# Reordered startup schedule for the first batch's attention, weight-building and residual stages, with the second-norm transpose split into a transpose stage and a copy stage

A Trainium2 kernel in raw Bass, reviewed for correctness before it was run.

## The reference

~~~python
import numpy as np
import jax
import jax.numpy as jnp
def _softmax(x, axis=-1):
    return jax.nn.softmax(x, axis=axis)
def _gelu(x):
    return jax.nn.gelu(x, approximate=True)
def _silu(x):
    return jax.nn.silu(x)
def _sigmoid(x):
    return jax.nn.sigmoid(x)
def _layernorm(x, axis=-1, eps=1e-05):
    m = jnp.mean(x, axis=axis, keepdims=True)
    v = jnp.var(x, axis=axis, keepdims=True)
    return (x - m) / jnp.sqrt(v + eps)
def _scatter_add(tgt, idx, src, axis=0):
    return tgt.at[idx].add(src)
def _segment_sum(src, seg, n):
    return jax.ops.segment_sum(src, seg, n)
kernel_name = 'mk_xattn_ffn_d1_seqx_r4_129f37'
def setup_inputs(seed: int=0):
    np.random.seed(seed)
    _w = jnp.asarray
    def _rec_inputs():
        import jax
        import jax.numpy as jnp
        _rk = jax.random.key(seed)
        x = 7.22e-05 + 1 * jax.random.normal(jax.random.fold_in(_rk, 1), (4, 512, 512), jnp.float32)
        _lenS = 512 - jax.random.randint(jax.random.fold_in(_rk, 7), (4,), 0, max(1, 512 // 4) + 1, jnp.int32)
        _lenS2 = 512 - jax.random.randint(jax.random.fold_in(_rk, 8), (4,), 0, max(1, 512 // 4) + 1, jnp.int32)
        _ctx_1024P = jax.random.normal(jax.random.fold_in(_rk, 11), (4, 16, 256), jnp.float32)
        _ctx_1024c = jax.random.dirichlet(jax.random.fold_in(_rk, 511), 0.3 * jnp.ones((16,), jnp.float32), (4, 512))
        _ctx_1024t = jnp.einsum('bsk,bkd->bsd', _ctx_1024c, _ctx_1024P)
        _ctx_1024t = _ctx_1024t * jax.lax.rsqrt(jnp.mean(jnp.square(_ctx_1024t)) + 1e-12) * 0.953939
        ctx_1024 = 2.81802e-05 + 1.00001 * (_ctx_1024t + 0.3 * jax.random.normal(jax.random.fold_in(_rk, 611), (4, 512, 256), jnp.float32))
        return (x, ctx_1024)
    x, ctx_1024 = _rec_inputs()
    def _L0_xattn_setup():
        import jax, jax.numpy as jnp
        import numpy as np
        key = jax.random.key(seed)
        ks = jax.random.split(key, 6)
        B, L, N, C, D = (8, 128, 512, 256, 128)
        return {'teacher_logits': jax.random.normal(ks[0], (B, L, N), dtype=jnp.float32), 'teacher_features': jax.random.normal(ks[1], (B, N, C), dtype=jnp.float32), 'Wq': jax.random.normal(ks[2], (D, C), dtype=jnp.float32) * (1.0 / np.sqrt(C)), 'bq': jnp.zeros((D,), dtype=jnp.float32), 'Wk': jax.random.normal(ks[3], (D, C), dtype=jnp.float32) * (1.0 / np.sqrt(C)), 'bk': jnp.zeros((D,), dtype=jnp.float32)}
    _L0_xattn_all = _L0_xattn_setup()
    _L0_xattn_in = {k: v for k, v in _L0_xattn_all.items() if k in ('Wq', 'bq', 'Wk', 'bk')}
    del _L0_xattn_all
    def _L0_ffn_setup():
        import jax, jax.numpy as jnp
        import numpy as np
        HIDDEN = 512
        INTER = 2048
        COMPRESSION = 128.9
        def _n_ctrl(out_size, in_size):
            return max(16, int(out_size * in_size / COMPRESSION))
        def _catmull_rom_grid(n_ctrl, n_samples):
            t = np.linspace(0.0, n_ctrl - 1.0, n_samples, dtype=np.float64)
            i = np.clip(np.floor(t).astype(np.int64), 0, n_ctrl - 2)
            f = (t - i).astype(np.float32)
            idx = np.stack([np.clip(i + k, 0, n_ctrl - 1) for k in (-1, 0, 1, 2)], axis=0)
            return (jnp.asarray(idx.astype(np.int32)), jnp.asarray(f))
        def spline_reconstruct(control_points, out_size, in_size):
            n = out_size * in_size
            idx, f = _catmull_rom_grid(control_points.shape[0], n)
            p0, p1, p2, p3 = (control_points[idx[0]], control_points[idx[1]], control_points[idx[2]], control_points[idx[3]])
            f2 = f * f
            f3 = f2 * f
            w = 0.5 * (2.0 * p1 + (p2 - p0) * f + (2.0 * p0 - 5.0 * p1 + 4.0 * p2 - p3) * f2 + (3.0 * p1 - p0 - 3.0 * p2 + p3) * f3)
            return w.reshape(out_size, in_size)
        key = jax.random.key(seed)
        k0, k1, k2, k3 = jax.random.split(key, 4)
        hidden_states = jax.random.normal(k0, (4, 512, HIDDEN), dtype=jnp.float32)
        gate_cp = jax.random.normal(k1, (_n_ctrl(INTER, HIDDEN),), dtype=jnp.float32) * 0.02
        up_cp = jax.random.normal(k2, (_n_ctrl(INTER, HIDDEN),), dtype=jnp.float32) * 0.02
        down_cp = jax.random.normal(k3, (_n_ctrl(HIDDEN, INTER),), dtype=jnp.float32) * 0.02
        return {'hidden_states': hidden_states, 'gate_cp': gate_cp, 'up_cp': up_cp, 'down_cp': down_cp}
    _L0_ffn_all = _L0_ffn_setup()
    _L0_ffn_in = {k: v for k, v in _L0_ffn_all.items() if k in ('gate_cp', 'up_cp', 'down_cp')}
    del _L0_ffn_all
    return {'x': x, 'ctx_1024': ctx_1024, 'L0_xattn_Wq': _L0_xattn_in['Wq'], 'L0_xattn_bq': _L0_xattn_in['bq'], 'L0_xattn_Wk': _L0_xattn_in['Wk'], 'L0_xattn_bk': _L0_xattn_in['bk'], 'L0_ffn_gate_cp': _L0_ffn_in['gate_cp'], 'L0_ffn_up_cp': _L0_ffn_in['up_cp'], 'L0_ffn_down_cp': _L0_ffn_in['down_cp']}
def reference(x, ctx_1024, L0_xattn_Wq, L0_xattn_bq, L0_xattn_Wk, L0_xattn_bk, L0_ffn_gate_cp, L0_ffn_up_cp, L0_ffn_down_cp):
    import jax
    import jax.numpy as jnp
    def _L0_xattn_ref(teacher_logits, teacher_features, Wq, bq, Wk, bk):
        import jax, jax.numpy as jnp
        import numpy as np
        query = jnp.einsum('bnc,dc->bnd', teacher_features, Wq) + bq
        key = jnp.einsum('bnc,dc->bnd', teacher_features, Wk) + bk
        energy = jnp.einsum('bnd,bmd->bnm', query, key)
        attention = jax.nn.softmax(energy, axis=-1)
        x_m = jnp.einsum('bln,bmn->blm', teacher_logits, attention)
        return x_m
    def _L0_ffn_ref(hidden_states, gate_cp, up_cp, down_cp):
        import jax, jax.numpy as jnp
        import numpy as np
        HIDDEN = 512
        INTER = 2048
        COMPRESSION = 128.9
        def _n_ctrl(out_size, in_size):
            return max(16, int(out_size * in_size / COMPRESSION))
        def _catmull_rom_grid(n_ctrl, n_samples):
            t = np.linspace(0.0, n_ctrl - 1.0, n_samples, dtype=np.float64)
            i = np.clip(np.floor(t).astype(np.int64), 0, n_ctrl - 2)
            f = (t - i).astype(np.float32)
            idx = np.stack([np.clip(i + k, 0, n_ctrl - 1) for k in (-1, 0, 1, 2)], axis=0)
            return (jnp.asarray(idx.astype(np.int32)), jnp.asarray(f))
        def spline_reconstruct(control_points, out_size, in_size):
            n = out_size * in_size
            idx, f = _catmull_rom_grid(control_points.shape[0], n)
            p0, p1, p2, p3 = (control_points[idx[0]], control_points[idx[1]], control_points[idx[2]], control_points[idx[3]])
            f2 = f * f
            f3 = f2 * f
            w = 0.5 * (2.0 * p1 + (p2 - p0) * f + (2.0 * p0 - 5.0 * p1 + 4.0 * p2 - p3) * f2 + (3.0 * p1 - p0 - 3.0 * p2 + p3) * f3)
            return w.reshape(out_size, in_size)
        gate_w = spline_reconstruct(gate_cp, INTER, HIDDEN)
        up_w = spline_reconstruct(up_cp, INTER, HIDDEN)
        down_w = spline_reconstruct(down_cp, HIDDEN, INTER)
        gate = jnp.einsum('bsh,ih->bsi', hidden_states, gate_w)
        up = jnp.einsum('bsh,ih->bsi', hidden_states, up_w)
        inter = jax.nn.silu(gate) * up
        return jnp.einsum('bsi,hi->bsh', inter, down_w)
    x = x + _L0_xattn_ref(_layernorm(x, axis=-1), ctx_1024, L0_xattn_Wq, L0_xattn_bq, L0_xattn_Wk, L0_xattn_bk)
    x = x + _L0_ffn_ref(_layernorm(x, axis=-1), L0_ffn_gate_cp, L0_ffn_up_cp, L0_ffn_down_cp)
    return x
_drawn_inputs = setup_inputs
def setup_inputs(seed=0):
    import zlib
    import numpy as np
    out = dict(_drawn_inputs(seed))
    spreads = {'L0_xattn_bq': (0.0, 0.1), 'L0_xattn_bk': (0.0, 0.1)}
    factors = {}
    for name, (base, spread) in spreads.items():
        noise = np.random.default_rng([zlib.crc32(name.encode()), seed]).standard_normal(out[name].shape)
        drawn = base * np.exp(spread * noise) if base else spread * noise
        out[name] = jnp.asarray(drawn.astype(out[name].dtype))
    for name, factor in factors.items():
        out[name] = (out[name] * factor).astype(out[name].dtype)
    return out
~~~

## The kernel before

This version passed the check below.

Parts that the change does not touch are left out, as marked.

~~~python
import numpy as np
import concourse.bass as bass
from concourse import mybir
from contextlib import ExitStack
BF16 = mybir.dt.np(mybir.dt.bfloat16)
B, TOK, HID, CTX, DK, INTER = 4, 512, 512, 256, 128, 2048
NCTRL = int(INTER * HID / 128.9)
STEP = (NCTRL - 1) / (INTER * HID - 1)
PERIOD = 1 / STEP
P = 128
NT = HID // P
CLS = 4
MT = INTER // P
G_NODES = 4 * CLS + 1
G_FN = 2 * G_NODES
G_K = 3 * G_FN
WIN = 4
D_NODES = 16
D_FN = 2 * D_NODES
D_CELLS = WIN * (D_NODES - 1)
LAG = 3
CHUNKS = 3 * 4
HALF = 64
WIDTH = PERIOD / 4
S2, S3 = 256.0, 2048.0
EPS = 1e-5
# ... lines 27 to 70 left out
def constants():
# ... lines 72 to 78 left out
    c["g_basis"] = np.tile(u.transpose(1, 0, 2)[:, :, None], (1, 1, 3, 1)).reshape(P, CLS * G_K).astype(np.float32)
# ... lines 80 to 97 left out
    c["g_pick"] = np.tile(pick.reshape(32, CLS * 2 * P), (4, 1)).astype(BF16)
# ... lines 99 to 105 left out
    c["d_coef"] = coef.reshape(P, NT * WIN * D_NODES * 8).astype(np.float32)
    basis, spread = np.zeros((P, MT, D_FN)), np.zeros((HALF, MT, P))
    left, right = dn[:, :-1].ravel(), dn[:, 1:].ravel()
    row0 = hidden * (INTER * STEP)
# ... lines 110 to 114 left out
    for m in range(MT):
        basis[:, m], k = basis_at(tiles[m].astype(float), dn[m // CLS])
        k = k + (m // CLS) * (D_NODES - 1)
        spread[k, m, np.arange(P)] = 0.5 / S2
        r2[:, m], r3[:, m] = cell_residual(tiles[m][:, None], left[k][:, None], right[k][:, None], place[k])
    c["d_basis"] = basis.reshape(P, MT * D_FN).astype(np.float32)
    c["d_spread"] = np.tile(spread.reshape(HALF, INTER), (2, 1)).astype(BF16)
# ... lines 122 to 125 left out
def xattn_spline_ffn_kernel(nc: bass.Bass, d, out: bass.AP):
    f32, f32r, bf16, fp16 = mybir.dt.float32, mybir.dt.float32r, mybir.dt.bfloat16, mybir.dt.float16
    ALU, ACT, AX = mybir.AluOpType, mybir.ActivationFunctionType, mybir.AxisListType
    ctx = ExitStack()
    with ctx:
        def sb(name, shape, dt, stack=ctx):
            return stack.enter_context(nc.sbuf_tensor(name, shape, dt))
        def sem(name):
            return ctx.enter_context(nc.semaphore(name))
# ... lines 135 to 164 left out
        nmr1 = sb("nmr1", [P, NT], f32)
        xn2, xn2T, xn2r, xm = xT, prob, xh, qk
        prep = ExitStack()
        coef = sb("coef", [P, MT, G_NODES, 2, 4], f32, prep)
# ... lines 169 to 179 left out
        knots = sb("knots", [P, 5, HID], f32, prep)
        spread = sb("spread", [P, MT, P], bf16, prep)
        prep.close()
        d_r = sb("d_r", [P, MT, HID], f32r)
# ... lines 184 to 200 left out
                dst = gu_v[k // 4][:, 4 * g:4 * g + 4].rearrange("p m i -> p (m i)")
            else:
                tiles, fn, copies, low = NT, D_FN, 4, 3
                cf, pt = d_coef[:, g], down_pt[:, g]
                dst = d_v[:, g]
            nodes = tiles * fn // 2
            pr = prod[:, slot, 0:nodes * 8]
            val = fval[:, slot, 0:tiles * fn]
            st = stack[:, slot, 0:tiles * copies * fn]
            return dict(nodes=nodes, low=low, coef=cf, points=pt.broadcast_to([P, nodes, 2, 4]), prod=pr, sums=val, dst=dst,
                        val=val.rearrange("p (m f) -> p m f", m=tiles), copies=copies, width=copies * fn,
                        stack=st, parts=st.rearrange("p (m k f) -> p m k f", m=tiles, k=copies))
        bank = [ctx.enter_context(nc.psum_tensor(f"bank{n}", [P, 512], f32)) for n in range(8)]
        gbank, ubank, obank = bank[0:2], bank[2:4], bank[0:4]
        zgbank, zdbank = bank[4], [bank[5], bank[4], bank[5], bank[4]]
        abank = bank[6:8]
        names = """wqk_in bqk_in ident_in basis_in ctx_in x_in xt_in win_in r_in node_in upnode_in dnode_in dbasis_in knot_in
            rd0_in rd1_in rd2_in out_stored
            consts_set win_hi win_split jump_sums jump_k2 jump_c jump_d jump_hi jump_split res_mm res_mul res_done
            tap_mul tap_sum stack_hi stack_done stack_mm stack_out du_hi du_done
            qk_mm qk_done energy_mm max_done exp_done rinv_done prob_done pT_mm ph_done pl_done
            stats1 mv1_done ve1_done rstd1_done nmr_done xh_done xsplit_done xm_mm xm_scaled x1_added
            stats2 mv2_done ve2_done rstd2_done xn2_done xn2T_mm xn2t_copied xn2r_done
            x1_kept zg_mm zg_hi zg_done g_mm u_mm silu_done mult_done ih_done il_done zd_mm zd_hi zd_done
            out_mm out_added"""
        s = {n: sem(n) for n in names.split()}
        def attention_only(st):
            chunks, residuals = iter(range(CHUNKS + 2)), iter(range(2 * CLS + MT))
            def coefficients(count=1):
                for _ in range(count):
                    k = next(chunks)
                    if k < CHUNKS:
                        st.tap_products(k)
                    if 1 <= k <= CHUNKS:
                        st.tap_sums(k - 1)
                    if k >= 2:
                        st.stack_parts(k - 2)
            def residual(count=1):
                for _ in range(count):
                    r = next(residuals)
                    st.residual(r)
                    if r + 2 < 2 * CLS + MT:
                        st.spread(r + 2)
            st.split_windows()
            st.qk(0)
            st.spread(0)
            st.spread(1)
            st.energy(0, 0)
            st.energy(0, 1)
            st.softmax(0, 0)
            st.softmax(0, 1)
            st.energy(0, 2)
            residual()
            st.energy(0, 3)
            st.softmax(0, 2)
            st.softmax(0, 3)
            coefficients()
            residual()
            st.scale(0)
            for t in range(NT):
                st.prob_t(0, t)
                residual()
                coefficients()
                st.split_prob(0, t)
            st.jump_inputs()
            st.split_x(0)
            st.jumps()
            for t in range(2):
                st.xm(0, t)
                residual()
                coefficients()
            st.stats(0)
            coefficients()
            st.mean_shift(0)
            for t in range(NT):
                st.add_xm(0, t)
                if t + 2 < NT:
                    st.xm(0, t + 2)
                residual()
                coefficients()
                residual()
            st.down_factors()
            for t in range(NT):
                st.norm_t(0, t)
                residual(2)
                if t < 2:
                    coefficients()
        def ffn(st, b, a=None):
            st.project(b)
            if a is not None:
                st.qk(a)
            for m in range(MT):
                st.gate_up(b, m)
                if m >= LAG:
                    st.down_basis(b, m - LAG)
                    if (m - LAG) % CLS == CLS - 1:
                        st.down_split(b, (m - LAG) // CLS)
                if a is not None:
                    if m == 1:
                        st.energy(a, 0)
                        st.energy(a, 1)
                        st.softmax(a, 0)
                        st.softmax(a, 1)
                    if m == 2:
                        st.energy(a, 2)
                        st.energy(a, 3)
                        st.softmax(a, 2)
                        st.softmax(a, 3)
                    if m == 5:
                        st.scale(a)
                    if 8 <= m < 8 + NT:
                        st.prob_t(a, m - 8)
                        st.split_prob(a, m - 8)
            if a is not None:
                st.split_x(a)
            st.down(b, 0, range(MT - LAG))
            for m in range(MT - LAG, MT):
                st.down_basis(b, m)
            st.down_split(b, WIN - 1)
            st.down(b, 0, range(MT - LAG, MT))
            st.down(b, 1, range(MT))
            if a is not None:
                st.stats(a)
            st.down_tail(b, 0)
            if a is not None:
                st.mean_shift(a)
                for t in range(NT):
                    st.xm(a, t)
                    st.add_xm(a, t)
            st.down_tail(b, 1)
            st.down(b, 2, range(MT))
            st.down_tail(b, 2)
            if a is not None:
                for t in range(NT):
                    st.norm_t(a, t)
            st.down(b, 3, range(MT))
            st.down_tail(b, 3)
        def program(eng, st):
            attention_only(st)
            with eng.Fori(0, B - 1) as b:
                ffn(st, b, b + 1)
            ffn(st, B - 1)
        block = ctx.enter_context(nc.Block())
        @block.sync
        def _(sp):
            def load(dst, name, signal):
                sp.dma_start(dst, d[name]).then_inc(s[signal], 16)
            load(wqk[:, 0], "wqT", "wqk_in")
            load(wqk[:, 1], "wkT", "wqk_in")
            sp.dma_start(ctxT[:], d["ctxT"][0]).then_inc(s["ctx_in"], 16)
            load(bqk[:, 0:1], "bq", "bqk_in")
            load(bqk[:, 1:2], "bk", "bqk_in")
            for n, name in enumerate(("g_win", "g_win", "u_win", "u_win")):
                load(win[32 * n:32 * n + 32, :], name, "win_in")
            load(pick[:].rearrange("p a k n -> p (a k n)"), "g_pick", "win_in")
            load(g_winlow[:], "g_winlow", "win_in")
            load(r2g, "g_r2", "r_in")
            load(r3g, "g_r3", "r_in")
            load(coef[:].rearrange("p m n v t -> p (m n v t)"), "g_coef", "node_in")
            load(gate_pt[:].rearrange("p m n v t -> p (m n v t)"), "g_node", "node_in")
            load(ident[:], "ident", "ident_in")
            load(up_pt[:].rearrange("p m n v t -> p (m n v t)"), "u_node", "upnode_in")
            sp.dma_start(xT[:], d["xT"][0]).then_inc(s["xt_in"], 16)
            sp.dma_start(x[:], d["x"][0]).then_inc(s["x_in"], 16)
            load(d_coef[:].rearrange("p m n v t -> p (m n v t)"), "d_coef", "dnode_in")
            load(down_pt[:].rearrange("p m n v t -> p (m n v t)"), "d_node", "dnode_in")
            load(knots[:].rearrange("p w n -> p (w n)"), "d_knot", "knot_in")
            load(spread[:].rearrange("p m n -> p (m n)"), "d_spread", "knot_in")
            load(basis_f[:].rearrange("p m n -> p (m n)"), "d_basis", "dbasis_in")
            load(g_basis[:].rearrange("p a n -> p (a n)"), "g_basis", "basis_in")
            load(g_low[:], "g_low", "basis_in")
            load(d_low[:], "d_low", "basis_in")
            def quarter(slot, q):
                for n in range(2):
                    sp.dma_start(rd[slot][n], d[f"d_r{n + 2}"][q]).then_inc(s[f"rd{slot}_in"], 16)
            sp.wait_ge(s["res_mul"], 4 * CLS)
            quarter(0, 0)
# ... lines 378 to 402 left out
        def _(act):
            class Stages:
# ... lines 405 to 427 left out
                def scale(b):
                    pass
                def spread(r):
                    pass
                def residual(r):
                    pass
                def prob_t(b, t):
                    pass
                def split_prob(b, t):
                    act.wait_ge(s["pT_mm"], NT * b + t + 1)
                    nc.scalar.activation(ph[:, t], abank[t % 2][:], ACT.Copy).then_inc(s["ph_done"], 1)
                def split_x(b):
                    pass
                def tap_products(k):
                    pass
                def tap_sums(k):
                    c = chunk(k)
                    act.wait_ge(s["tap_sum"], k + 1)
                    if k >= 2:
                        act.wait_ge(s["stack_mm"], k - 1)
                    for n in range(c["low"]):
                        last = nc.scalar.activation(c["parts"][:, :, n].bitcast(f32r), c["val"], ACT.Copy)
                    last.then_inc(s["stack_hi"], 1)
                def stack_parts(k):
                    dst = chunk(k)["dst"]
                    act.wait_ge(s["stack_mm"], k + 1)
                    nc.scalar.activation(dst, bank[4 + k % 2][0:dst.shape[0], :], ACT.Copy).then_inc(s["stack_out"], 1)
                def jump_inputs():
                    act.wait_ge(s["knot_in"], 32)
                    nc.scalar.activation(knots[:, 2], knots[:, 2], ACT.Copy, scale=0.75).then_inc(s["jump_k2"], 1)
                def jumps():
                    for k in range(2):
                        act.wait_ge(s["jump_d"], k + 1)
                        nc.scalar.activation(jump[k], (ja, jb)[k], ACT.Copy).then_inc(s["jump_hi"], 1)
                def down_factors():
                    act.wait_ge(s["dbasis_in"], 16)
                    for k in (0, 1, 3):
                        last = nc.scalar.activation(d_u[:, :, k], basis_f[:], ACT.Copy)
                    last.then_inc(s["du_hi"], 1)
                def xm(b, t):
                    pass
                def add_xm(b, t):
                    act.wait_ge(s["xm_mm"], NT * b + t + 1)
                    if t == 0:
                        act.wait_ge(s["nmr_done"], b + 1)
                    if t >= 2:
                        act.wait_ge(s["x1_added"], NT * b + t - 1)
                    nc.scalar.activation(xm_[:, t % 2], abank[t % 2][:], ACT.Identity, bias=nmr1[:, t:t + 1],
                                         scale=rstd1[:, t:t + 1]).then_inc(s["xm_scaled"], 1)
                def norm_t(b, t):
                    act.wait_ge(s["xn2T_mm"], NT * b + t + 1)
                    nc.scalar.activation(xn2T[:, t], abank[t % 2][:], ACT.Copy).then_inc(s["xn2t_copied"], 1)
                def project(b):
                    act.wait_ge(s["zg_mm"], b + 1)
                    if isinstance(b, int) and b == 0 or not isinstance(b, int):
                        act.wait_ge(s["res_done"], 2 * CLS + MT)
                    nc.scalar.activation(zg, zgbank[0:G_K, :], ACT.Copy).then_inc(s["zg_hi"], 1)
                def gate_up(b, m):
                    act.wait_ge(s["g_mm"], MT * b + m + 1)
                    if m >= 3:
                        act.wait_ge(s["il_done"], MT * b + m - 2)
                    nc.scalar.activation(inter[:, m % 3], gbank[m % 2][:], ACT.Silu).then_inc(s["silu_done"], 1)
                def down_basis(b, m):
                    pass
                def down_split(b, w):
                    act.wait_ge(s["zd_mm"], MT * b + CLS * (w + 1))
                    nc.scalar.activation(zd[:, w], zdbank[w][:], ACT.Copy).then_inc(s["zd_hi"], 1)
                def down(b, t, tiles):
                    pass
                def down_tail(b, t):
                    pass
            qk_, xm_ = qk, xm
            program(act, Stages)
        @block.vector
        def _(dve):
            V = nc.vector
            class Stages:
                def split_windows():
                    V.memset(eps[:], EPS)
                    V.memset(ones[:], 1.0).then_inc(s["out_stored"], 1)
                    V.memset(neghalf[:], -0.5).then_inc(s["consts_set"], 1)
                    dve.wait_ge(s["win_hi"], 1)
                    V.scalar_tensor_tensor(win_hl, win_h, g_winlow[:], win, ALU.mult, ALU.add).then_inc(s["win_split"], 1)
                def qk(b):
                    pass
                def stats(b):
                    dve.wait_ge(s["x_in"], 16 * (b + 1))
                    for t in range(NT):
                        last = V.bn_stats(bst1[:, t], x[:, t])
                    last.then_inc(s["stats1"], 1)
                    dve.wait_ge(s["consts_set"], 1)
                    dve.wait_ge(s["stats1"], b + 1)
                    for t in range(NT):
                        last = V.bn_aggr(mv1[:, t], bst1[:, t])
# ... lines 522 to 530 left out
                def scale(b):
# ... lines 532 to 534 left out
                    for t in range(NT):
                        V.tensor_scalar(prob[:, t], prob[:, t], rinv[:, t:t + 1], None, ALU.mult).then_inc(s["prob_done"], 1)
                def spread(r):
                    pass
                def residual(r):
                    dve.wait_ge(s["res_mm"], r + 1)
                    if r == 0:
# ... lines 542 to 552 left out
                    for k, part in enumerate(parts):
                        V.tensor_tensor(prod2[:, r % 2, k], bank[2 * (r % 2) + k][:], part, ALU.mult).then_inc(s["res_mul"], 1)
                def prob_t(b, t):
                    pass
                def split_prob(b, t):
                    dve.wait_ge(s["ph_done"], NT * b + t + 1)
                    V.tensor_tensor(pl[:, t], abank[t % 2][:], ph[:, t].bitcast(f32), ALU.subtract).then_inc(s["pl_done"], 1)
                def split_x(b):
                    dve.wait_ge(s["xt_in"], 16 * (b + 1))
                    dve.wait_ge(s["u_mm"], MT * b)
# ... lines 563 to 566 left out
                    pass
                def tap_sums(k):
                    c = chunk(k)
                    dve.wait_ge(s["tap_mul"], k + 1)
                    if k >= 2:
                        dve.wait_ge(s["stack_done"], k - 1)
                    V.tensor_reduce(c["sums"], c["prod"].rearrange("p (n t) -> p n t", t=4), AX.X, ALU.add).then_inc(s["tap_sum"], 1)
                def stack_parts(k):
                    c = chunk(k)
                    dve.wait_ge(s["stack_hi"], k + 1)
                    V.tensor_tensor(c["parts"][:, :, c["low"]].bitcast(f32r), c["val"], c["parts"][:, :, 0], ALU.subtract).then_inc(s["stack_done"], 1)
                def jump_inputs():
                    pass
                def jumps():
                    dve.wait_ge(s["jump_sums"], 4)
                    V.scalar_tensor_tensor(ja, jb, 2.0, ja, ALU.mult, ALU.add).then_inc(s["jump_d"], 1)
                    V.scalar_tensor_tensor(knots[:, 0], knots[:, 1], -4.0, knots[:, 0], ALU.mult, ALU.add).then_inc(s["jump_c"], 1)
                    dve.wait_ge(s["jump_k2"], 1)
                    dve.wait_ge(s["jump_c"], 1)
                    dve.wait_ge(s["jump_d"], 1)
                    V.scalar_tensor_tensor(jb, knots[:, 0], S2 / S3, knots[:, 2], ALU.mult, ALU.add).then_inc(s["jump_d"], 1)
                    for k in range(2):
                        dve.wait_ge(s["jump_hi"], k + 1)
                        V.tensor_tensor(jump[k][HALF:P], (ja, jb)[k][HALF:P], jump[k][HALF:P], ALU.subtract).then_inc(s["jump_split"], 1)
                def down_factors():
                    dve.wait_ge(s["du_hi"], 1)
                    V.tensor_tensor(d_u[:, :, 2], basis_f[:], d_u[:, :, 0].bitcast(f32), ALU.subtract).then_inc(s["du_done"], 1)
                def xm(b, t):
                    pass
                def add_xm(b, t):
                    dve.wait_ge(s["xm_scaled"], NT * b + t + 1)
                    V.tensor_tensor(x[:, t], x[:, t], xm_[:, t % 2], ALU.add).then_inc(s["x1_added"], 1)
                    dve.wait_ge(s["x1_added"], NT * b + t + 1)
                    V.bn_stats(bst2[:, t], x[:, t]).then_inc(s["stats2"], 1)
                    dve.wait_ge(s["consts_set"], 1)
                    dve.wait_ge(s["stats2"], NT * b + t + 1)
                    V.bn_aggr(mv2[:, t], bst2[:, t]).then_inc(s["mv2_done"], 1)
                    if t:
                        normalise(b, t - 1)
                    if t == NT - 1:
                        normalise(b, t)
                def norm_t(b, t):
                    dve.wait_ge(s["xn2t_copied"], NT * b + t + 1)
                    V.tensor_copy(xn2r[:, t], xn2T[:, t]).then_inc(s["xn2r_done"], 1)
                def project(b):
                    dve.wait_ge(s["zg_hi"], b + 1)
                    dve.wait_ge(s["basis_in"], 3 * 16)
                    V.scalar_tensor_tensor(zg, zg.bitcast(f32), g_low[:], zgbank[0:G_K, :], ALU.mult, ALU.add).then_inc(s["zg_done"], 1)
                def gate_up(b, m):
                    dve.wait_ge(s["silu_done"], MT * b + m + 1)
                    dve.wait_ge(s["u_mm"], MT * b + m + 1)
                    V.tensor_tensor(inter[:, m % 3], inter[:, m % 3], ubank[m % 2][:], ALU.mult).then_inc(s["mult_done"], 1)
                    dve.wait_ge(s["mult_done"], MT * b + m + 1)
                    V.tensor_copy(ih[:, m], inter[:, m % 3]).then_inc(s["ih_done"], 1)
                def down_basis(b, m):
                    pass
                def down_split(b, w):
                    dve.wait_ge(s["zd_hi"], WIN * b + w + 1)
                    V.scalar_tensor_tensor(zd[:, w], zd[:, w].bitcast(f32), d_low[:], zdbank[w][:], ALU.mult, ALU.add).then_inc(s["zd_done"], 1)
                def down(b, t, tiles):
                    pass
                def down_tail(b, t):
                    dve.wait_ge(s["out_mm"], NT * b + t + 1)
                    dve.wait_ge(s["x1_kept"], b + 1)
                    V.tensor_tensor(xres[:, t], xres[:, t], obank[t][:], ALU.add).then_inc(s["out_added"], 1)
            def normalise(b, t):
                dve.wait_ge(s["rstd2_done"], NT * b + t + 1)
                V.tensor_scalar(xn2[:, t], x[:, t], mv2[:, t, 0:1], rstd2[:, t:t + 1], ALU.subtract, ALU.mult).then_inc(s["xn2_done"], 1)
            xm_ = xm
            program(dve, Stages)
        @block.gpsimd
        def _(pool):
            G = nc.gpsimd
            class Stages:
                def split_windows():
                    pass
                def qk(b):
                    pass
                def stats(b):
                    pool.wait_ge(s["consts_set"], 1)
                    pool.wait_ge(s["mv1_done"], b + 1)
                    G.tensor_tensor(ve1[:], mv1[:, :, 1], eps[:], ALU.add).then_inc(s["ve1_done"], 1)
                    pool.wait_ge(s["ve1_done"], b + 1)
                    G.tensor_tensor(rstd1[:], ve1[:], neghalf[:], ALU.pow).then_inc(s["rstd1_done"], 1)
                def energy(b, t):
                    pass
# ... lines 653 to 656 left out
                def scale(b):
                    pass
                def spread(r):
                    pass
                def residual(r):
                    pool.wait_ge(s["res_mul"], 2 * r + 2)
                    if r < 2 * CLS:
# ... lines 664 to 669 left out
                        if r == 2 * CLS + MT - 2:
                            pool.wait_ge(s["du_done"], 1)
                        dst = d_r[:, r - 2 * CLS]
                    G.tensor_tensor(dst, prod2[:, r % 2, 0], prod2[:, r % 2, 1], ALU.add).then_inc(s["res_done"], 1)
                def prob_t(b, t):
                    pass
                def split_prob(b, t):
                    pass
                def split_x(b):
                    pass
                def tap_products(k):
                    c = chunk(k)
                    if k in (0, 4, 8):
                        need, count = {0: ("node_in", 32), 4: ("upnode_in", 16), 8: ("dnode_in", 32)}[k]
                        pool.wait_ge(s[need], count)
                    if k >= 2:
                        pool.wait_ge(s["tap_sum"], k - 1)
                    G.tensor_tensor(c["prod"].rearrange("p (n v t) -> p n v t", v=2, t=4), c["coef"], c["points"], ALU.mult).then_inc(s["tap_mul"], 1)
                def tap_sums(k):
                    pass
                def stack_parts(k):
                    pass
                def jump_inputs():
                    pool.wait_ge(s["knot_in"], 32)
                    pool.wait_ge(s["win_split"], 1)
                    G.tensor_tensor(ja, knots[:, 0], knots[:, 4], ALU.subtract).then_inc(s["jump_sums"], 1)
                    G.tensor_tensor(jb, knots[:, 3], knots[:, 1], ALU.subtract).then_inc(s["jump_sums"], 1)
                    pool.wait_ge(s["jump_sums"], 2)
                    G.tensor_tensor(knots[:, 0], knots[:, 0], knots[:, 4], ALU.add).then_inc(s["jump_sums"], 1)
                    G.tensor_tensor(knots[:, 1], knots[:, 1], knots[:, 3], ALU.add).then_inc(s["jump_sums"], 1)
                def jumps():
                    pass
                def down_factors():
                    pass
                def xm(b, t):
                    pass
                def add_xm(b, t):
                    pool.wait_ge(s["mv2_done"], NT * b + t + 1)
                    G.tensor_tensor(ve2[:, t:t + 1], mv2[:, t, 1:2], eps[:, t:t + 1], ALU.add).then_inc(s["ve2_done"], 1)
                    pool.wait_ge(s["ve2_done"], NT * b + t + 1)
                    G.tensor_tensor(rstd2[:, t:t + 1], ve2[:, t:t + 1], neghalf[:, t:t + 1], ALU.pow).then_inc(s["rstd2_done"], 1)
                def norm_t(b, t):
                    pass
                def project(b):
                    pool.wait_ge(s["res_done"], 2 * CLS + MT)
                    pool.wait_ge(s["x1_added"], NT * (b + 1))
                    pool.wait_ge(s["out_stored"], 16 * NT * b + 1)
                    G.tensor_tensor(xres[:], x[:], ones[:].broadcast_to([P, NT, HID]), ALU.mult).then_inc(s["x1_kept"], 1)
                def gate_up(b, m):
                    pool.wait_ge(s["ih_done"], MT * b + m + 1)
                    if m >= 2:
                        pool.wait_ge(s["zd_mm"], MT * b + m - 1)
                    G.tensor_tensor(il[:, m % 2], inter[:, m % 3], ih[:, m].bitcast(f32), ALU.subtract).then_inc(s["il_done"], 1)
                def down_basis(b, m):
                    pass
                def down_split(b, w):
                    pass
                def down(b, t, tiles):
                    pass
                def down_tail(b, t):
                    pass
            program(pool, Stages)
        @block.tensor
        def _(pe):
            mm = nc.tensor.matmul
            class Stages:
                def split_windows():
                    pe.wait_ge(s["wqk_in"], 2 * 16)
                def qk(b):
                    pe.wait_ge(s["ctx_in"], 16 * (b + 1))
                    pe.wait_ge(s["xn2t_copied"], NT * b)
                    for n in range(2):
                        for c in range(CTX // P):
                            last = mm(abank[n][:], wqk[:, n, c], ctxT[:, c], start=c == 0, stop=c == CTX // P - 1)
                        last.then_inc(s["qk_mm"], 1)
                def stats(b):
                    pass
                def energy(b, t):
                    if t == 0:
                        pe.wait_ge(s["qk_done"], 2 * b + 2)
                    if t >= 2:
                        pe.wait_ge(s["exp_done"], NT * b + t - 1)
                    mm(abank[t % 2][:], qk_[:, 0, t * P:(t + 1) * P], qk_[:, 1], start=True, stop=True).then_inc(s["energy_mm"], 1)
# ... lines 753 to 756 left out
                def scale(b):
                    pass
                def residual(r):
                    pass
                def spread(r):
                    if r >= 2:
                        pe.wait_ge(s["res_mul"], 2 * (r - 1))
# ... lines 764 to 774 left out
                    last.then_inc(s["res_mm"], 1)
                def prob_t(b, t):
                    if t == 0:
                        pe.wait_ge(s["ident_in"], 16)
# ... lines 779 to 783 left out
                    last.then_inc(s["pT_mm"], 1)
                def split_prob(b, t):
                    pass
                def split_x(b):
                    pass
                def tap_products(k):
                    pass
                def tap_sums(k):
                    pass
                def stack_parts(k):
                    c = chunk(k)
                    if k == 0:
                        pe.wait_ge(s["ident_in"], 16)
                    pe.wait_ge(s["stack_done"], k + 1)
                    if k >= 2:
                        pe.wait_ge(s["stack_out"], k - 1)
                    for n in range(4):
                        last = nc.tensor.transpose(bank[4 + k % 2][0:c["width"], n * P:(n + 1) * P],
                                                   c["stack"][:, n * c["width"]:(n + 1) * c["width"]], ident[:])
                    last.then_inc(s["stack_mm"], 1)
                def jump_inputs():
                    pass
                def jumps():
                    pass
                def down_factors():
                    pass
                def xm(b, t):
                    if t == 0:
                        pe.wait_ge(s["xsplit_done"], b + 1)
                        pe.wait_ge(s["pl_done"], NT * (b + 1))
                    if t >= 2:
                        pe.wait_ge(s["xm_scaled"], NT * b + t - 1)
                    c = slice(t * P, (t + 1) * P)
                    for n in range(NT):
                        mm(abank[t % 2][:], xh[:, n, c], ph[:, n], start=n == 0, stop=False)
                        mm(abank[t % 2][:], xh[:, n, c], pl[:, n], start=False, stop=False)
                        last = mm(abank[t % 2][:], xl[:, n, c], ph[:, n], start=False, stop=n == NT - 1)
                    last.then_inc(s["xm_mm"], 1)
                def add_xm(b, t):
                    pass
                def norm_t(b, t):
                    if t == 0:
                        pe.wait_ge(s["xn2_done"], NT * (b + 1))
                        pe.wait_ge(s["xm_scaled"], NT * (b + 1))
                    if t >= 2:
                        pe.wait_ge(s["xn2t_copied"], NT * b + t - 1)
                    for l in range(NT):
                        last = nc.tensor.transpose(abank[t % 2][:, l * P:(l + 1) * P], xn2[:, l, t * P:(t + 1) * P], ident[:])
                    last.then_inc(s["xn2T_mm"], 1)
                def project(b):
                    pe.wait_ge(s["xn2t_copied"], NT * (b + 1))
                    pe.wait_ge(s["stack_out"], CHUNKS)
                    pe.wait_ge(s["basis_in"], 3 * 16)
                    for a in range(CLS):
                        last = mm(zgbank[0:G_K, :], g_basis[:, a], xn2T[:, a], start=a == 0, stop=a == CLS - 1)
                    last.then_inc(s["zg_mm"], 1)
                def gate_up(b, m):
                    w, a = m // CLS, m % CLS
                    if m == 0:
                        pe.wait_ge(s["zg_done"], b + 1)
                        pe.wait_ge(s["xn2r_done"], NT * (b + 1))
                        pe.wait_ge(s["res_done"], 2 * CLS + MT)
                    for n, (dst, read) in enumerate(((gbank, "silu_done"), (ubank, "mult_done"))):
                        if m >= 2:
                            pe.wait_ge(s[read], MT * b + m - 1)
                        mm(dst[m % 2][:], gu_r[n][:, a, w * P:(w + 1) * P], xn2r[:, a], start=True, stop=False)
                    for n, (dst, done) in enumerate(((gbank, "g_mm"), (ubank, "u_mm"))):
                        mm(dst[m % 2][:], gu_v[n][:, m], zg, start=False, stop=True).then_inc(s[done], 1)
                def down_basis(b, m):
                    w, a = m // CLS, m % CLS
                    if a == 0 and w >= 2:
                        pe.wait_ge(s["zd_done"], WIN * b + w - 1)
                    if m == 0:
                        pe.wait_ge(s["du_done"], 1)
                    pe.wait_ge(s["il_done"], MT * b + m + 1)
                    u = d_u[:, m].rearrange("p k f -> p (k f)")
                    mm(zdbank[w][:], u, ih[:, m], start=a == 0, stop=False)
                    mm(zdbank[w][:], u, il[:, m % 2], start=False, stop=a == CLS - 1).then_inc(s["zd_mm"], 1)
                def down_split(b, w):
                    pass
                def down(b, t, tiles):
                    if t == 0:
                        if tiles[0] == 0:
                            pe.wait_ge(s["silu_done"], MT * b + MT - 1)
                        pe.wait_ge(s["ih_done"], MT * b + tiles[-1] + 1)
                    if t == 1:
                        pe.wait_ge(s["mult_done"], MT * (b + 1))
                    for m in tiles:
                        mm(obank[t][:], ih[:, m, t * P:(t + 1) * P], d_r[:, m], start=m == 0, stop=False)
                def down_tail(b, t):
                    if t == 0:
# ... lines 875 to 877 left out
                    last.then_inc(s["out_mm"], 1)
            qk_, spread_ = qk, spread
            program(pe, Stages)
def kernel(x, ctx_1024, L0_xattn_Wq, L0_xattn_bq, L0_xattn_Wk, L0_xattn_bk, L0_ffn_gate_cp, L0_ffn_up_cp, L0_ffn_down_cp):
# ... lines 882 to 897 left out
    d = {k[3:]: nc.dram_tensor(k, v.shape, mybir.dt.from_np(v.dtype), kind="ExternalInput").ap() for k, v in arrays.items()}
    out = nc.dram_tensor("out", (B, NT, P, HID), mybir.dt.float32, kind="ExternalOutput").ap()
# ... lines 900 to 904 left out
~~~

## The change

The prologue `attention_only` is rearranged so that the engines wait less on one another while batch 0's attention overlaps the building of the spline weights. Coefficient chunks start earlier, the probability transposes run two ahead of their splits, and the down-projection jumps move behind the first `xm` tiles. `spread(8)` and `spread(9)` become explicit calls after the jumps. `norm_t` now holds only the PE transposes, and a new `cast_t` holds the ScalarE and VectorE copies, so transposes can run ahead of the copies. The FFN loop calls the two back to back and keeps its order.

~~~diff
--- before.py
+++ after.py
@@ -238,9 +238,9 @@
             def residual(count=1):
                 for _ in range(count):
                     r = next(residuals)
                     st.residual(r)
-                    if r + 2 < 2 * CLS + MT:
+                    if r + 2 < 2 * CLS or 2 * CLS <= r < 2 * CLS + MT - 2:
                         st.spread(r + 2)
             st.split_windows()
             st.qk(0)
             st.spread(0)
@@ -249,43 +249,59 @@
             st.energy(0, 1)
             st.softmax(0, 0)
             st.softmax(0, 1)
             st.energy(0, 2)
+            coefficients()
             residual()
             st.energy(0, 3)
             st.softmax(0, 2)
             st.softmax(0, 3)
             coefficients()
-            residual()
             st.scale(0)
+            st.prob_t(0, 0)
+            st.prob_t(0, 1)
+            residual(2)
+            coefficients()
             for t in range(NT):
-                st.prob_t(0, t)
+                st.split_prob(0, t)
+                if t + 2 < NT:
+                    st.prob_t(0, t + 2)
                 residual()
                 coefficients()
-                st.split_prob(0, t)
+            st.split_x(0)
+            st.xm(0, 0)
+            st.xm(0, 1)
             st.jump_inputs()
-            st.split_x(0)
-            st.jumps()
-            for t in range(2):
-                st.xm(0, t)
-                residual()
-                coefficients()
             st.stats(0)
             coefficients()
             st.mean_shift(0)
+            st.add_xm(0, 0)
+            st.xm(0, 2)
+            st.jumps()
+            residual()
+            coefficients()
+            st.spread(8)
+            st.spread(9)
+            st.add_xm(0, 1)
+            st.xm(0, 3)
+            residual(2)
+            coefficients()
+            st.add_xm(0, 2)
+            residual(2)
+            coefficients()
+            st.add_xm(0, 3)
+            residual(2)
+            coefficients()
+            st.down_factors()
+            st.norm_t(0, 0)
+            st.norm_t(0, 1)
+            residual(2)
+            coefficients(2)
             for t in range(NT):
-                st.add_xm(0, t)
+                st.cast_t(0, t)
                 if t + 2 < NT:
-                    st.xm(0, t + 2)
-                residual()
-                coefficients()
-                residual()
-            st.down_factors()
-            for t in range(NT):
-                st.norm_t(0, t)
+                    st.norm_t(0, t + 2)
                 residual(2)
-                if t < 2:
-                    coefficients()
         def ffn(st, b, a=None):
             st.project(b)
             if a is not None:
                 st.qk(a)
@@ -332,8 +348,9 @@
             st.down_tail(b, 2)
             if a is not None:
                 for t in range(NT):
                     st.norm_t(a, t)
+                    st.cast_t(a, t)
             st.down(b, 3, range(MT))
             st.down_tail(b, 3)
         def program(eng, st):
             attention_only(st)
@@ -473,11 +490,13 @@
                     if t >= 2:
                         act.wait_ge(s["x1_added"], NT * b + t - 1)
                     nc.scalar.activation(xm_[:, t % 2], abank[t % 2][:], ACT.Identity, bias=nmr1[:, t:t + 1],
                                          scale=rstd1[:, t:t + 1]).then_inc(s["xm_scaled"], 1)
-                def norm_t(b, t):
+                def cast_t(b, t):
                     act.wait_ge(s["xn2T_mm"], NT * b + t + 1)
                     nc.scalar.activation(xn2T[:, t], abank[t % 2][:], ACT.Copy).then_inc(s["xn2t_copied"], 1)
+                def norm_t(b, t):
+                    pass
                 def project(b):
                     act.wait_ge(s["zg_mm"], b + 1)
                     if isinstance(b, int) and b == 0 or not isinstance(b, int):
                         act.wait_ge(s["res_done"], 2 * CLS + MT)
@@ -604,11 +623,13 @@
                     if t:
                         normalise(b, t - 1)
                     if t == NT - 1:
                         normalise(b, t)
-                def norm_t(b, t):
+                def cast_t(b, t):
                     dve.wait_ge(s["xn2t_copied"], NT * b + t + 1)
                     V.tensor_copy(xn2r[:, t], xn2T[:, t]).then_inc(s["xn2r_done"], 1)
+                def norm_t(b, t):
+                    pass
                 def project(b):
                     dve.wait_ge(s["zg_hi"], b + 1)
                     dve.wait_ge(s["basis_in"], 3 * 16)
                     V.scalar_tensor_tensor(zg, zg.bitcast(f32), g_low[:], zgbank[0:G_K, :], ALU.mult, ALU.add).then_inc(s["zg_done"], 1)
@@ -707,8 +728,10 @@
                     pool.wait_ge(s["mv2_done"], NT * b + t + 1)
                     G.tensor_tensor(ve2[:, t:t + 1], mv2[:, t, 1:2], eps[:, t:t + 1], ALU.add).then_inc(s["ve2_done"], 1)
                     pool.wait_ge(s["ve2_done"], NT * b + t + 1)
                     G.tensor_tensor(rstd2[:, t:t + 1], ve2[:, t:t + 1], neghalf[:, t:t + 1], ALU.pow).then_inc(s["rstd2_done"], 1)
+                def cast_t(b, t):
+                    pass
                 def norm_t(b, t):
                     pass
                 def project(b):
                     pool.wait_ge(s["res_done"], 2 * CLS + MT)
@@ -829,8 +852,10 @@
                         pe.wait_ge(s["xn2t_copied"], NT * b + t - 1)
                     for l in range(NT):
                         last = nc.tensor.transpose(abank[t % 2][:, l * P:(l + 1) * P], xn2[:, l, t * P:(t + 1) * P], ident[:])
                     last.then_inc(s["xn2T_mm"], 1)
+                def cast_t(b, t):
+                    pass
                 def project(b):
                     pe.wait_ge(s["xn2t_copied"], NT * (b + 1))
                     pe.wait_ge(s["stack_out"], CHUNKS)
                     pe.wait_ge(s["basis_in"], 3 * 16)
~~~

## The check

The check is the build for the chip, then a run in the instruction-level simulator with its race detector on. The run must end, and the outputs must be finite and agree with the reference within bounds. The ways it can end:

A. it passes
B. a data race: two accesses to the same memory (SBUF, PSUM or DRAM) that nothing orders, a PSUM bank conflict among them
C. a semaphore race: a wait that different increments can meet, or an increment or clear that is not ordered with a wait and can change what the wait sees
D. deadlock or hang: instructions wait on each other for ever, whether the build finds the cycle, the simulator stops, or the run times out
E. NaN or inf turns up in an output or on the way
F. wrong values: finite, but they differ from the reference by more than the check allows
G. a read of memory that was never written or still holds another tile's data, or an access out of bounds
H. the build refuses the kernel: no space, an operand or instruction that the hardware rules do not allow, or a check of the builder such as low-precision accumulation
I. the chip stops the program with an error

## The review, before the run

All four compute engines walk the same stage list. A wait is therefore safe from deadlock when its producer sits earlier in that list, or earlier in the same stage without a cycle.

**Generator counts.** `coefficients` must run CHUNKS + 2 = 14 times. The new list gives 1+1+1+4+1+1+1+1+1+2 = 14. `residual` must run 24 times, and the list gives 1+2+4+1+2+2+2+2+8 = 24. Spreads 0 and 1 are explicit, r=0..5 issue 2..7, r=6 and r=7 issue none, 8 and 9 are explicit, and r=8..21 issue 10..23. Each index occurs once and in order, so `res_mm` counts still match.

**Banks 0–3.** `spread(r)` waits for `res_mul >= 2*(r-1)`. `spread(8)` needs 14 (r=6) and `spread(9)` needs 16 (r=7). Both residuals stand earlier in the list.

**abank, probability transposes.** PE now issues `prob_t` 0 and 1 before any split, but PE's `split_prob` was always `pass`. Tiles 0 and 1 use different banks. Tile t+2 follows `split_prob(t)`, whose last reader raises `pl_done`. PE's reuse wait for `prob_t` is left out of the listing. The FFN already relies on it, and the other two-bank stages use `t >= 2`. If it waited from t=1, PE would stall before `stack_parts(0)`, ScalarE would stall on `stack_mm`, and the kernel would hang.

**abank, xm and norm.** `xm(0,0)` waits for `pl_done` 4, covering both banks. `xm` 2 and 3 follow `add_xm` 0 and 1 and wait for `xm_scaled` 1 and 2. `norm_t(0,0)` waits for `xn2_done` 4 and `xm_scaled` 4. `norm_t` 2 and 3 wait for `xn2t_copied` 1 and 2, which `cast_t` 0 and 1 raise just before them.

**Aliases `xn2, xn2T, xn2r, xm = xT, prob, xh, qk`.** `cast_t` still waits for `xn2T_mm`. PE raises that after all its reads of `prob` and `xh`. `xm` is written after `xm_mm`, which follows the energies.

**Coefficient pipeline.** Chunks move earlier, but slot reuse is guarded by `tap_sum`, `stack_done`, `stack_mm` and `stack_out`, not by position. Banks 4 and 5 have no other user before `project`, which waits for `stack_out` 12.

**Jumps.** `jump_inputs` and `jumps` move later, still ahead of `residual(7)` and `spread(8)`. ScalarE reaches `jumps` after `add_xm(0,0)`, which needs only `xm_mm` 1 and `nmr_done` 1. DVE's `jump_sums` 4 comes from Pool's earlier stage. `res_mul` 14 no longer implies finished jumps, so unless another of PE's waits covers them `spread(8)` needs its own wait. `jump_split` is raised for that purpose, though its waiter is not shown.

**d_r over closed prep buffers.** This deserves the least trust, because the Pool waits and some allocations are hidden. By size, `coef` (8704 B) lies under `d_r[0..4]`. For every r from 8 to 23, the stages before it include all those before it in the old order. For example, r=8 now follows chunk 8 instead of 7, and r=16 follows chunk 13 instead of 11. Hidden `tap_mul`-style waits remain satisfiable, and no overwrite comes before its old reads. r=22 still follows `down_factors`, which raises `du_done`.

**SP quarter loads.** The first waits for `res_mul` 16 (r=7), which still follows the jumps on DVE. The superset argument covers r=8, 12, 16 and 20, so a later SP wait cannot depend on a stage that now comes after its consumer.

**Late chain.** PE runs norm 0 and 1, then `spread` 16 and 17 (`res_mul` 30 and 32), then stacks 10 and 11, then norm 2. ScalarE finishes stack 11 before `cast_t(0,0)`. No cycle appears.

**FFN and completeness.** `cast_t` exists on ScalarE, VectorE, GpSimd and PE. `norm_t(a, t)` followed by `cast_t(a, t)` gives each engine its old order. The arithmetic and dtypes are unchanged.

Chances: A 89%, B 4%, C 1%, D 3%, E 0.5%, F 1%, G 1%, H 0.4%, I 0.1%.

Forecast: A

## The result

The version passed the check.

## An earlier try

An earlier version of this change deadlocked:

~~~text
DeadlockException: Deadlock detected!
simulate(): machine quiescent with 16 timeline(s) still parked — deadlock:
  core 0 I-1170: parked on SemWait { wait: SyncWait { sync_type: semaphore, id: 159, ant_name: Some("mv2_done"), wait_mode: sem_ge_imm, wait_value: Some(1), wait_reg: None }, receive_overhead_ns: 35 }
  core 0 I-1172: parked on DeviceAcquire { device: Engine { engine: Pool, component: WAIT_STAGE }, role: OTHER, parts: DeviceParts { mask: 65535, mode: 0 } }
  core 0 I-1174: parked on DeviceAcquire { device: Engine { engine: Pool, component: WAIT_STAGE }, role: OTHER, parts: DeviceParts { mask: 65535, mode: 0 } }
  core 0 I-1176: parked on DeviceAcquire { device: Engine { engine: Pool, component: WAIT_STAGE }, role: OTHER, parts: DeviceParts { mask: 65535, mode: 0 } }
  core 0 I-1495: parked on DeviceAcquire { device: Engine { engine: PE, component: WAIT_STAGE }, role: OTHER, parts: DeviceParts { mask: 65535, mode: 0 } }
  core 0 I-1495: parked on SemWait { wait: SyncWait { sync_type: semaphore, id: 126, ant_name: Some("jump_split"), wait_mode: sem_ge_imm, wait_value: Some(2), wait_reg: None }, receive_overhead_ns: 29 }
[cut]
~~~

From that version to this one:

~~~diff
--- before.py
+++ after.py
@@ -233,19 +233,19 @@
                         st.tap_products(k)
                     if 1 <= k <= CHUNKS:
                         st.tap_sums(k - 1)
                     if k >= 2:
                         st.stack_parts(k - 2)
             def residual(count=1):
                 for _ in range(count):
                     r = next(residuals)
                     st.residual(r)
-                    if r + 2 < 2 * CLS + MT:
+                    if r + 2 < 2 * CLS or 2 * CLS <= r < 2 * CLS + MT - 2:
                         st.spread(r + 2)
             st.split_windows()
             st.qk(0)
             st.spread(0)
             st.spread(1)
             st.energy(0, 0)
             st.energy(0, 1)
             st.softmax(0, 0)
             st.softmax(0, 1)
@@ -273,33 +273,35 @@
             st.jump_inputs()
             st.stats(0)
             coefficients()
             st.mean_shift(0)
             st.add_xm(0, 0)
             st.xm(0, 2)
             st.jumps()
             residual()
             coefficients()
+            st.spread(8)
+            st.spread(9)
             st.add_xm(0, 1)
             st.xm(0, 3)
             residual(2)
             coefficients()
             st.add_xm(0, 2)
             residual(2)
             coefficients()
             st.add_xm(0, 3)
             residual(2)
             coefficients()
             st.down_factors()
             st.norm_t(0, 0)
             st.norm_t(0, 1)
             residual(2)
-            coefficients()
+            coefficients(2)
             for t in range(NT):
                 st.cast_t(0, t)
                 if t + 2 < NT:
                     st.norm_t(0, t + 2)
                 residual(2)
         def ffn(st, b, a=None):
             st.project(b)
             if a is not None:
                 st.qk(a)
~~~

## Which parts matter

Each of these was run through the same check:

- the change without its part at lines 242 to 242 (from `if r + 2 < 2 * CLS + MT:`) of the kernel before: deadlocked ("DeadlockException: Deadlock detected! / simulate(): machine quiescent with 16 timeline(s) still parked — deadlock: /   core 0 I-1174: parked on SemWait { wait: SyncWait { sync_type: semaphore, id: 159, ant_name: Some("mv2_done"), wait_mode: sem_ge_imm, wait_value: Some(1), wait_reg: None }, receive_overhead_ns: 35 }")
- the change without its part at lines 253 to 271 (from `residual()`) of the kernel before: was refused by the build ("StopIteration:  /   line 517, in _: program(act, Stages) /   line 354, in program: attention_only(st)")
- the change without its part at lines 275 to 287 (from `for t in range(NT):`) of the kernel before: deadlocked ("DeadlockException: Deadlock detected! / simulate(): machine quiescent with 37 timeline(s) still parked — deadlock: /   core 0 I-1148: parked on SemWait { wait: SyncWait { sync_type: semaphore, id: 128, ant_name: Some("res_mul"), wait_mode: sem_ge_imm, wait_value: Some(18), wait_reg: None }, receive_overhead_ns: 8 }")

## Why

The riskiest place is the link between the down-projection jumps and `spread(8)`. Any stage order has to respect it, because all four compute engines walk the same list.

**The earlier try shows the cycle.** There `residual` still issued `spread(r + 2)` for every r up to 21. Its calls ran r=0, then r=1 and 2, then r=3 to 6 in the four trips of the `split_prob` loop, so `spread(8)` fell in the last trip (t=3).

In code order the waiter came first. After PE's `spread(8)` came `xm(0, 0)`, then `add_xm(0, 0)`, then `st.jumps()`. The tool found a PE instruction parked on `jump_split` at 2. DVE raises that semaphore only in `jumps`, twice.

DVE could not get there. Its `add_xm(0, 0)` waits on `xm_scaled`, ScalarE raises that after `xm_mm`, and PE raises `xm_mm` in `xm(0, 0)`, behind its own parked wait. Pool's wait on `mv2_done` at 1 is the same stall seen from `add_xm`. The stage that holds the `jump_split` wait is in lines left out, so placing it in `spread(8)` is an inference. The missing `mv2_done` supports it, because it fits PE being stuck before `xm(0, 0)` finished.

**Why the final order holds.** The condition `if r + 2 < 2 * CLS or 2 * CLS <= r < 2 * CLS + MT - 2:` issues nothing at r=6 and r=7. The explicit `st.spread(8)` and `st.spread(9)` stand after `jumps`, `xm(0, 0)` and `add_xm(0, 0)`. Their `res_mul` waits, `2 * (r - 1)`, are 14 and 16. Residuals 6 and 7 supply them, two increments each, and both stand earlier. Restoring the old condition brought back the deadlock on `mv2_done`.

**Without the later part**, `jumps`, `spread(8)` and `spread(9)` are never called. `res_mul` stops at 16 after r=7. DVE's `residual(8)` needs `res_mm` 9, but only eight spreads have run, and PE's `spread(10)` waits for `res_mul` 18. The tool line shows a wait for 18. Pool's `residual(8)` also asks for 18, and some SP waits are left out, so the line alone does not name the engine.

**Counts.** The new list calls `coefficients` 14 times (`CHUNKS + 2`) and `residual` 24 times. With the old middle part the residuals come to 8 + 17 = 25, and the build stopped with StopIteration. So an excess is caught when the program is built.

A shortfall is not. The earlier try had 13 coefficient calls, so `stack_parts(11)` would never run and `project`'s `pe.wait_ge(s["stack_out"], CHUNKS)` would see 11 of 12. `coefficients(2)` repairs that. The hang from this alone was not run, because the jump cycle stopped that version first.

**Two-bank reuse of `abank`.** `xm(0, 2)` and `xm(0, 3)` wait for `xm_scaled` 1 and 2. `norm_t(0, 2)` and `norm_t(0, 3)` wait for `xn2t_copied` 1 and 2, which `cast_t(0, 0)` and `cast_t(0, 1)` raise, and those stand earlier in the list. In the FFN, `norm_t` followed directly by `cast_t` keeps each engine's old order. Leaving `cast_t` out of the FFN was not run.

**`d_r` over the closed prep buffers.** Every residual from r=8 keeps all its old predecessors. For instance, r=8 now follows nine coefficient calls where it followed eight. The pass under the race detector agrees, but which hidden waits order these accesses is not settled.

## On a chip

No chip run and no timing is shown, so whether the new order shortens the prologue is open. The bank reuse rests on the semaphores in the code and the detector's pass. The Trainium skill's PSUM page says the chip does not arbitrate two engines on one bank and quadrant but reports an error and can return wrong data, so a missed ordering would matter there.

## The review in hindsight

The forecast was right. Two steps decided it: the generator counts, "1+1+1+4+1+1+1+1+1+2 = 14" and "1+2+4+1+2+2+2+2+8 = 24", and the note that "`spread(8)` needs its own wait", with `jumps` placed ahead of it. The deadlock trace confirms a PE wait on `jump_split` at 2. The review also checked that ScalarE reaches `jumps` after `add_xm(0,0)`, "which needs only `xm_mm` 1", which is the other half of the cycle in the earlier try.

The runs shown do not test the ranking of the risks for this version, though the failures among its variants lean towards deadlock. The place given least trust was `d_r` over the prep buffers, and a data race got 4% against 3% for a deadlock. The failing variants shown were two deadlocks of variants, one deadlocked earlier try and one build refusal over an exhausted iterator, with no race among them.

The conditional worry about PE's reuse wait in `prob_t` is closed by the pass: the hang described there did not happen.

## What to carry to other kernels

When a shared stage list is reordered, place each wait and its producer in the list and follow the producer's own waits back. A stage that waits for a later one hangs if that later one needs work queued behind the waiter, as `spread(8)` and `jumps` did in the earlier try. Recount every stage drawn from an iterator: one call too many stopped a variant's build with StopIteration, while one call too few in the earlier try raised no such stop and can be found by comparing the final semaphore count with its wait. When a helper stops issuing a stage for some indices, check that explicit calls supply exactly those indices.
